# A change to a kernel

A Trainium2 kernel in raw Bass for eight cores. Each change is traced through the code before it is run; then its result is given, and at the end why.

## The inputs

The reference program's inputs, by name, type and shape, before any split over the cores:

~~~text
L0_attn_x: float32 [8, 2048, 1024]
L0_attn_time_decay: float32 [64]
L0_attn_time_first: float32 [64]
L0_attn_key_w: float32 [64, 1024]
L0_attn_value_w: float32 [64, 1024]
L0_attn_output_w: float32 [1024, 64]
L0_attn_time_shift_gates: float32 [1024]
L0_attn_ln_w: float32 [1024]
L0_attn_ln_b: float32 [1024]
L0_ffn_W1: float32 [4096, 1024]
L0_ffn_b1: float32 [4096]
L0_ffn_W2: float32 [1024, 4096]
L0_ffn_b2: float32 [1024]
L1_attn_W_x: float32 [2048, 1024]
L1_attn_b_x: float32 [2048]
L1_attn_W_dt: float32 [1024, 1024]
L1_attn_b_dt: float32 [1024]
L1_attn_A_log: float32 [1024]
L1_ffn_weight: float32 [1024, 1024]
~~~

## The kernel

This version passes the check below. Parts that the changes do not touch are left out, as marked.

~~~python
import contextlib
import numpy as np
import ml_dtypes
import concourse.bass as bass
import concourse.mybir as mybir
from concourse.bass_utils import run_bass_kernel_spmd
F32 = mybir.dt.float32
BF16 = mybir.dt.bfloat16
FP8 = mybir.dt.float8e4
I32 = mybir.dt.int32
Alu = mybir.AluOpType
Act = mybir.ActivationFunctionType
# ... lines 13 to 20 left out
B, S, D, N, FF = 8, 2048, 1024, 64, 4096
DC = D // 128
J = FF // 128
G = 4
GW = S // G
TT = GW // 128
class Chain:
    def __init__(self, sem):
        self.sem, self.n = sem, 0
    def __call__(self, ins):
        ins.then_inc(self.sem, 1)
        self.n += 1
        return self.n
def build_core():
    nc = bass.Bass("TRN2", target_bir_lowering=False)
    ins, outs = {}, {}
    def I(name, shape, dt=F32):
        ins[name] = nc.dram_tensor(name, shape, dt, kind="ExternalInput").ap()
        return ins[name]
    x_in = I("x", [S, D])
    xT = I("xT", [D, S])
    w1p = I("w1p", [128, J * 1024])
    w2p = I("w2p", [128, J * 1024])
    l1p = I("l1p", [128, 32 * 1024])
    kvt = I("kvt", [128, 2 * DC * N])
    owt = I("owt", [N, D])
# ... lines 47 to 52 left out
    outs["outT"] = nc.dram_tensor("outT", [D, S], F32, kind="ExternalOutput").ap()
    outT = outs["outT"]
    with contextlib.ExitStack() as EX:
        E = EX.enter_context
        fence = E(nc.sbuf_tensor("fence", [128, 212800], mybir.dt.uint8))
        BASE = 16512
        ZU = 1024
        XB = ZU + 32 * 4096
        Y = XB + 4 * 8192
        YT = Y + 8192
        YX = YT + 9 * 2048
        CB = YX + 3 * 2048 + 2 * 2048 + 2048 + 4096 + 2048
        HOLE = ZU + 31 * 4096 + 3072
        def at(name, off, shape, dt):
            return nc.alloc_sbuf_tensor_at(name, shape, dt, offset=BASE + off)
        w1all = at("w1f", ZU, [128, J * 1024], F32)
        w1f = [w1all[:, 1024 * p:1024 * (p + 1)] for p in range(J)]
        w1q = [at("w1q%d" % p, ZU + 4096 * p - 1024, [128, 1024], FP8) for p in range(J)]
        hq = [at("hq%d" % p, ZU + 4096 * p, [128, GW], BF16) for p in range(J)]
# ... lines 72 to 79 stand in the diff
        x1n = (at("x1n0", YT, [128, D], F32), at("x1n1", YT + 4 * 2048, [128, D], F32))
        xn1t = at("xn1tok", YT + 2 * 2048, [128, D], BF16)
        qt = at("qtok", YT + 3 * 2048, [128, D], BF16)
        xr = [at("xring%d" % k, YX + 2048 * k, [128, GW], F32) for k in range(3)]
        sg = [at("sgate%d" % k, YX + 3 * 2048 + 2048 * k, [128, GW], F32) for k in range(2)]
# ... lines 85 to 92 stand in the diff
        xs = [at("xs%d" % k, YX + 4096 + 1024 * k, [128, GW], BF16) for k in range(2)]
        mixt = [at("mixt%d" % k, YX + 6144 + 2048 * k, [128, GW], F32) for k in range(2)]
        sqx = [at("sqx%d" % k, YX + 10240 + 1024 * k, [128, GW], BF16) for k in range(2)]
        kvs = at("kvs", YX + 12288, [128, 2 * DC * N], F32)
        AT = {n: at("at_" + n, YT + 2048 * i, [N, GW], F32) for i, n in
              enumerate(("msq", "rs", "kr", "vr", "kv", "st"))}
        o = CB
        identb = at("identb", o, [128, 128], BF16)
# ... lines 101 to 106 left out
        absc = at("absc", o + 2176, [128, 80], F32)
        bst = at("bst", o + 2496, [128, 48], F32)
        mv = at("mv", o + 2688, [128, 8], F32)
        rs4 = at("rs4", o + 2720, [128, 8], F32)
# ... lines 111 to 114 left out
        b2v, b1v = vp[:, 32:40], vp[:, 40:72]
        tdv, tfv = vp[0:N, 72:73], vp[0:N, 73:74]
        bdt, bx = vp[:, 74:82], vp[:, 82:98]
        gsig, gsig1m, aneg, atmp = sm[:, 0:8], sm[:, 8:16], sm[:, 16:24], sm[:, 24:32]
# ... lines 119 to 126 left out
        ps = E(nc.psum_tensor("ps", [128, 4096], F32))
        def bank(b):
            return ps[:, 512 * b:512 * (b + 1)]
        def pair(b):
            return ps[:, 512 * b:512 * (b + 2)]
# ... lines 132 to 146 stand in the diff
        s_sum, s_scm, s_scd = sem("wsum"), sem("scale_mm"), sem("scale_ready")
        s_tw1, s_td1, s_tw, s_td = sem("w1_int"), sem("w1_tern"), sem("w_int"), sem("w_tern")
        s_f1, s_gelu, s_f2, s_silu = sem("ffn1_mm"), sem("gelu"), sem("ffn2_mm"), sem("ep_silu")
        s_o, s_t, s_x1, s_cast = sem("o_mm"), sem("ep_mul"), sem("ep_add"), sem("x1_bf")
        s_t1s, s_bn2, s_rs2, s_nm2 = sem("ln2_tr_stat"), sem("ln2_stat"), sem("ln2_rstd"), sem("ln2_nmr")
        s_t1, s_n1, s_n2, s_amx = sem("ln2_tr"), sem("ln2_norm"), sem("ln2_norm_bf"), sem("ln2_amax")
        s_q1, s_q2, s_dg, s_rho = sem("q_round"), sem("q_bf"), sem("rho_diag"), sem("rho_mm")
        s_t2, s_t3, s_e2, s_e3, s_rrow = sem("xn1_tr"), sem("q_tr"), sem("xn1_evac"), sem("q_evac"), sem("rho_row")
        s_l1 = sem("l1_mm")
        s_z, s_bt, s_ct, s_E, s_dA = sem("z_out"), sem("b_out"), sem("c_out"), sem("e_held"), sem("dta")
        s_cc = sem("c_min")
        s_ez, s_ln, s_alp, s_tanh, s_gate = sem("exp_z"), sem("dt_made"), sem("alpha"), sem("tanh_c"), sem("gate")
        s_v, s_h, s_abv, s_abh, s_y = sem("v_made"), sem("h_scan"), sem("abs_v"), sem("abs_h"), sem("y_made")
        s_c = sem("dve_chain")
# ... lines 161 to 171 stand in the diff
            c, w = b // 4, b % 4
            return 48 + (c, 8 + c, 16 + c, 24 + c)[w]
        def act_abs(i):
# ... lines 175 to 202 stand in the diff
                        e.wait_ge(s_td, q - 32 + 1)
                    elif q < 96:
                        if act_abs(q - 64):
                            e.wait_ge(s_absa, n_abs(q - 64, True))
# ... lines 207 to 209 left out
                        e.wait_ge(s_td, q - 64 + 1)
                i = r % 32
                src = (w2p if r < 64 else l1p)[:, i * 1024:(i + 1) * 1024]
                e.dma_start(out=stg[k][:], in_=src).then_inc(s_S[k], 16)
# ... lines 214 to 219 stand in the diff
                    m = e.matmul(ps[0:N, 128 + h:129 + h], kvs[:, h * 512 + c * N:h * 512 + (c + 1) * N], lnb[:, c:c + 1],
                                 start=(c == 0), stop=(c == DC - 1))
            m.then_inc(s_su, 1)
            e.wait_ge(s_d0, 1)
            for h in range(2):
                for c in range(DC):
# ... lines 226 to 246 stand in the diff
                    st, sp = c == 0, c == DC - 1
                    n = a * DC + c
                    e.wait_ge(s_xs, n + 1)
                    e.matmul(bank(kb)[0:N, :], kvp[:, c * N:(c + 1) * N], xs[n % 2][:], start=st, stop=sp)
                    e.matmul(bank(kb + 1)[0:N, :], kvp[:, 512 + c * N:512 + (c + 1) * N], xs[n % 2][:], start=st, stop=sp)
                    e.matmul(bank(kb + 2)[0:N, :], oned[:], xs[n % 2][:], start=st, stop=sp)
                    e.matmul(bank(kb + 3)[0:N, :], oned[:], sqx[n % 2][:], start=st, stop=sp)._wait_ge(s_sq, n + 1).then_inc(s_kvm, 1)
            def scale(b, n, k):
                e.matmul(ps[:, 512 * b:512 * b + 1], onesf[:], wsum[n], start=True, stop=True)._wait_ge(s_sum, k + 1).then_inc(s_scm, 1)
            scale(3, "w1", 0)
            def ffn1(g, p):
# ... lines 258 to 265 left out
                m.then_inc(s_f1, 1)
            def ffn2(g, c):
                b = 4 + c % 2
                if c >= 2:
                    e.wait_ge(s_silu, g * DC + c - 1)
                else:
                    e.wait_ge(s_gelu, (g + 1) * J)
                for j in range(J):
                    m = e.matmul(bank(b), w2q[j][:, c * 128:(c + 1) * 128], hq[j][:], start=(j == 0), stop=(j == J - 1))
                m.then_inc(s_f2, 1)
            def omm(g, c, b):
                i = g * DC + c
                e.wait_ge(s_silu, i + 1)
                if c >= 2 and g:
                    e.wait_ge(s_t, i - 1)
                e.matmul(bank(b), owb[:, c * 128:(c + 1) * 128], states[:, g * GW:(g + 1) * GW], start=True, stop=True).then_inc(s_o, 1)
# ... lines 282 to 299 left out
            def tr_stat(g, tt):
# ... lines 301 to 303 left out
                if tt == 0:
                    e.wait_ge(s_cast, (g + 1) * DC)
                    e.wait_ge(s_t, (g + 1) * DC)
# ... lines 307 to 319 left out
            def tr_back(g, tt, q):
                if q:
                    e.wait_ge(s_e2, 4 * g + tt + 1)
                elif tt:
                    e.wait_ge(s_e3, 4 * g + tt)
                src = qt if q else xn1t
                e.wait_ge(s_q2 if q else s_n2, 4 * g + tt + 1)
                for c in range(DC):
                    m = e.matmul(ps[:, 3072 + 128 * c:3072 + 128 * (c + 1)], src[:, c * 128:(c + 1) * 128], identb[:],
                                 start=True, stop=True)
                m.then_inc(s_t3 if q else s_t2, 1)
                if q:
                    e.matmul(ps[:, 1536 + 128 * tt:1536 + 128 * (tt + 1)], onesf[:], diag[:], start=True, stop=True)._wait_ge(
                        s_dg, 4 * g + tt + 1).then_inc(s_rho, 1)
            def ln2_at(g, p):
                if 4 <= p < 8:
# ... lines 336 to 345 stand in the diff
            scale(3, "w2", 1)
            e.wait_ge(s_scd, 2)
            for j in range(J):
                e.wait_ge(s_td, j + 1)
                if j == 0:
                    e.wait_ge(s_gelu, J)
                for c in range(DC):
                    m = e.matmul(bank(c), w2q[j][:, c * 128:(c + 1) * 128], hq[j][:], start=(j == 0), stop=(j == J - 1))
                    if j == J - 1:
# ... lines 355 to 361 stand in the diff
                    ln2_at(g - 1, p)
                    if g == 1 and p < 3:
                        e.wait_ge(s_t, p + 1)
                    if g == 3 and p == 0:
                        e.wait_ge(s_xback, 16)
# ... lines 367 to 372 stand in the diff
                        scale(4, WN[k], k)
                        e.wait_ge(s_scd, k + 1)
                e.wait_ge(s_e3, 4 * g)
                e.wait_ge(s_rrow, g)
                e.wait_ge(s_gelu, (g + 1) * J)
                for c in range(DC):
                    if c >= 2:
                        omm(g, c - 2, 6 + c % 2)
# ... lines 381 to 383 left out
                omm(g, 7, 7)
            for p in range(J):
                ln2_at(G - 1, p)
            e.wait_ge(s_e3, 4 * G)
            e.wait_ge(s_rrow, G)
            for c in range(DC):
                l1(G - 1, c)
        @blk.vector
        def _(e):
            e.memset(c_eps, 1e-5)
# ... lines 394 to 399 stand in the diff
            n = dv(e.tensor_scalar(netf, etf, -1.0, None, Alu.mult)._wait_ge(s_a0, 6))
            e.tensor_copy(bvv, ps[0:N, 129:130])._wait_ge(s_su, 1)
            e.wait_ge(s_c, n)
            e.tensor_mul(ekb, netf, ps[0:N, 128:129])
            for c in range(DC):
                for h in range(2):
# ... lines 406 to 412 stand in the diff
                for h in range(2):
# ... lines 414 to 456 stand in the diff
                    s_mt, n + 1).then_inc(s_xs, 1)
            def post(a, st):
                kb = 4 * (a % 2)
                if st == 0:
# ... lines 461 to 463 left out
                    e.tensor_sub(AT["rs"][:], bank(kb + 3)[0:N, :], AT["msq"][:])._wait_ge(s_am, 4 * a + 1).then_inc(s_dp, 1)
                elif st == 1:
                    if a:
                        e.wait_ge(s_dp, 4 * a - 1)
                    e.tensor_mul(AT["kr"][:], bank(kb)[0:N, :], AT["rs"][:])._wait_ge(s_am, 4 * a + 3).then_inc(s_dp, 1)
                    n = dv(e.tensor_mul(AT["vr"][:], bank(kb + 1)[0:N, :], AT["rs"][:]))
                    return n
                elif st == 2:
                    e.wait_ge(s_c, dv.n)
                    e.scalar_tensor_tensor(AT["kv"][:], AT["vr"][:], bvv, AT["kr"][:], Alu.add, Alu.mult)._wait_ge(
                        s_am, 4 * a + 4).then_inc(s_dp, 1)
                    if a:
                        e.wait_ge(s_stb, a)
                        n = dv(e.tensor_copy(stc, AT["st"][:, GW - 1:GW]))
# ... lines 478 to 488 stand in the diff
            def scale(n, k, src, numel, eps, op1):
                m = dv(e.tensor_reduce(wsum[n], src, AxX, Alu.add))
                e.wait_ge(s_c, m)
                e.nop().then_inc(s_sum, 1)
                return lambda b: scale2(n, k, b, numel, eps, op1)
            def scale2(n, k, b, numel, eps, op1):
                m = dv(e.tensor_scalar(wscl[n], ps[:, 512 * b:512 * b + 1], 1.0 / numel, eps, Alu.mult, op1)._wait_ge(s_scm, k + 1))
                e.reciprocal(wrec[n], wscl[n])._wait_ge(s_c, m).then_inc(s_scd, 1)
# ... lines 497 to 503 left out
            def clip(T):
                r = 32 + T if T < 32 else 64 + T
                dst = w2q[T] if T < 32 else l1q[T - 32]
                e.tensor_scalar(dst[:], stg[s_slot(r)].bitcast(I32)[:], 1.0, -1.0, Alu.min, Alu.max, saturate=False)._wait_ge(
                    s_tw, T + 1).then_inc(s_td, 1)
            def absw(col, r, s):
                e.tensor_reduce(absc[:, col:col + 1], stg[s_slot(r)][:], AxX, Alu.add, apply_absolute_value=True)._wait_ge(
                    s_S[s_slot(r)], s_cnt(r)).then_inc(s, 1)
            for p in range(J):
                clip1(p)
                if p in (1, 3, 5):
                    post(G - 1, (p - 1) // 2)
                absw(16 + p, p, s_abs2)
            e.wait_ge(s_abs2, 32)
            scale("w2", 1, absc[:, 16:48], D * FF, 1e-8, Alu.max)(3)
            for T in range(32):
# ... lines 520 to 530 stand in the diff
                if k:
                    e.wait_ge(s_alp, k)
                e.wait_ge(s_rrow, g + 1)
                e.scalar_tensor_tensor(L["z"][:], bank(0), wscl["dt"], rrow[:], Alu.mult, Alu.mult)._wait_ge(s_l1, 4 * k + 1).then_inc(s_z, 1)
                e.scalar_tensor_tensor(L["bu"][:], bank(1), wscl["x"], rrow[:], Alu.mult, Alu.mult)._wait_ge(s_l1, 4 * k + 2).then_inc(s_bt, 1)
                n = dv(e.tensor_scalar(L["bu"][:], L["bu"][:], bx[:, c:c + 1], 5.0, Alu.add, Alu.min)._wait_ge(s_bt, k + 1))
                if k >= 2:
                    e.wait_ge(s_acc[k % 2], 16 * (k // 2))
                e.scalar_tensor_tensor(cb[:], bank(2), wscl["x"], rrow[:], Alu.mult, Alu.mult)._wait_ge(s_l1, 4 * k + 3).then_inc(s_ct, 1)
                e.tensor_scalar(cb[:], cb[:], bx[:, 8 + c:9 + c], 5.0, Alu.add, Alu.min)._wait_ge(s_ct, k + 1).then_inc(s_cc, 1)
                e.tensor_scalar(L["z"][:], L["z"][:], E_LO, E_HI, Alu.max, Alu.min)._wait_ge(s_ez, k + 1).then_inc(s_E, 1)
                return n
            def l1_rec_a(g, c, n):
                k = g * DC + c
                e.tensor_scalar(L["al"][:], L["z"][:], aneg[:, c:c + 1], -10.0, Alu.mult, Alu.max)._wait_ge(s_ln, k + 1).then_inc(s_dA, 1)
                e.wait_ge(s_c, n)
                return dv(e.scalar_tensor_tensor(L["bu"][:], L["bu"][:], -5.0, L["z"][:], Alu.max, Alu.mult))
            def l1_rec_b(g, c, n):
                k = g * DC + c
                e.wait_ge(s_c, n)
                e.tensor_mul(L["v"][:], L["al"][:], L["bu"][:])._wait_ge(s_alp, k + 1).then_inc(s_v, 1)
                if k:
                    e.wait_ge(s_y, k)
                e.tensor_tensor_scan(L["h"][:], L["al"][:], L["v"][:], hcar[:, c:c + 1] if g else 0.0, Alu.mult, Alu.add)._wait_ge(
# ... lines 555 to 557 left out
            def l1_tail(g, c, n):
# ... lines 559 to 561 left out
                m = dv(e.scalar_tensor_tensor(L["ha"][:], L["ha"][:], P_MIN, L["v"][:], Alu.max, Alu.max)._wait_ge(s_abh, k + 1))
                e.wait_ge(s_c, m)
                m = dv(e.tensor_tensor_scan(L["ha"][:], L["al"][:], L["ha"][:], mcar[:, c:c + 1] if g else 1.0, Alu.mult, Alu.is_ge))
# ... lines 565 to 568 left out
                m2 = dv(e.scalar_tensor_tensor(cb[:], cb[:], -T5, L["h"][:], Alu.max, Alu.mult)._wait_ge(s_tanh, k + 1))
                e.wait_ge(s_c, m2)
                m2 = dv(e.tensor_mul(cb[:], cb[:], L["ha"][:]))
                if g < G - 1:
                    e.tensor_copy(mcar[:, c:c + 1], L["ha"][:, GW - 1:GW])
                e.wait_ge(s_c, m2)
                e.tensor_mul(cb[:], cb[:], L["gt"][:])._wait_ge(s_gate, k + 1).then_inc(s_y, 1)
            def stat2(g, tt):
                b = 4 + 2 * (tt % 2)
                e.bn_stats(bst[:, 12 * tt:12 * tt + 6], bank(b))._wait_ge(s_t1s, 4 * g + tt + 1)
# ... lines 579 to 581 left out
                e.bn_aggr(mv[:, 2 * tt:2 * tt + 2], bst[:, 12 * tt:12 * tt + 12])._wait_ge(s_c, n).then_inc(s_bn2, 1)
# ... lines 583 to 588 left out
            def amax2(g, tt):
# ... lines 590 to 592 left out
                n = dv(e.tensor_reduce(amx[:, 4 * tt:4 * tt + 1], x1n[tt % 2][:], AxX, Alu.max, apply_absolute_value=True)._wait_ge(s_n1, i + 1))
                n = dv(e.tensor_scalar(amx[:, 4 * tt:4 * tt + 1], amx[:, 4 * tt:4 * tt + 1], 1e-5, None, Alu.max)._wait_ge(s_c, n))
                n = dv(e.reciprocal(amx[:, 4 * tt + 1:4 * tt + 2], amx[:, 4 * tt:4 * tt + 1])._wait_ge(s_c, n))
# ... lines 596 to 600 left out
            def quant2(g, tt):
# ... lines 602 to 604 left out
                e.tensor_scalar(qt[:], x1n[tt % 2][:], M23, None, Alu.subtract)._wait_ge(s_q1, i + 1).then_inc(s_q2, 1)
# ... lines 606 to 621 left out
            for g in range(1, G + 1):
# ... lines 623 to 633 left out
                if g == 1:
                    e.wait_ge(s_absa, 8)
# ... lines 636 to 659 left out
        def _(e):
            e.wait_ge(s_const, 80)
            e.activation(gsig, tsg, Act.Sigmoid).then_inc(s_a0, 1)
            e.activation(atmp, alog, Act.Abs).then_inc(s_a0, 1)
            e.activation(atmp, atmp, Act.Exp, scale=-1.0)._wait_ge(s_a0, 2).then_inc(s_a0, 1)
            e.activation(atmp, atmp, Act.Ln, bias=1.0)._wait_ge(s_a0, 3).then_inc(s_a0, 1)
            e.activation(wv, tdv, Act.Exp).then_inc(s_a0, 1)
            e.activation(etf, tfv, Act.Exp).then_inc(s_a0, 1)
            def abs1(i):
                if i == 0:
                    e.wait_ge(s_ow, 1)
# ... lines 671 to 683 stand in the diff
                e.wait_ge(s_nm, q + 1)
                for u in range(2):
# ... lines 686 to 697 stand in the diff
                    if a:
                        e.wait_ge(s_dp, 4 * a - 3)
                    e.activation(AT["msq"][:], bank(kb + 2)[0:N, :], Act.Square)._wait_ge(s_kvm, DC * (a + 1)).then_inc(s_am, 1)
                elif st == 1:
                    e.activation(AT["rs"][:], AT["rs"][:], Act.Ln, bias=c_eps[0:N, :])._wait_ge(s_dp, 4 * a + 1).then_inc(s_am, 1)
                    e.activation(AT["rs"][:], AT["rs"][:], Act.Exp, scale=-0.5)._wait_ge(s_am, 4 * a + 2).then_inc(s_am, 1)
                elif st == 2:
# ... lines 705 to 711 stand in the diff
                    post(a - 1, c // 2)
# ... lines 713 to 719 stand in the diff
                abs1(i1)
                i1 += 1
            post(G - 1, 0)
            def tern1(p):
                e.activation(w1f[p].bitcast(I32), w1f[p], Act.Copy, scale=wrec["w1"]).then_inc(s_tw1, 1)
            def tern(T):
                r = 32 + T if T < 32 else 64 + T
                k = s_slot(r)
                nm = "w2" if T < 32 else l1_kind(T - 32)
                e.activation(stg[k].bitcast(I32)[:], stg[k][:], Act.Copy, scale=wrec[nm])._wait_ge(s_S[k], s_cnt(r)).then_inc(s_tw, 1)
            def gelu(g, p):
                q = g * J + p
                if g and p == 0:
                    e.wait_ge(s_f2, g * DC)
                e.activation(hq[p][:], bank(p % 3), Act.Gelu, bias=b1v[:, p:p + 1])._wait_ge(s_f1, q + 1).then_inc(s_gelu, 1)
# ... lines 735 to 737 left out
            for p in range(J):
                if p + 2 < J:
                    tern1(p + 2)
                if p in (1, 3, 5):
                    post(G - 1, (p + 1) // 2)
                gelu(0, p)
            e.wait_ge(s_scd, 2)
            for T in range(32):
# ... lines 746 to 762 stand in the diff
                vv = mv.rearrange("p (k two) -> p k two", two=2)
                e.activation(rs4[:, 0:4], vv[:, :, 1], Act.Ln, bias=c_eps).then_inc(s_rs2, 1)
                e.activation(rs4[:, 0:4], rs4[:, 0:4], Act.Exp, scale=-0.5)._wait_ge(s_rs2, 2 * g + 1).then_inc(s_rs2, 1)
            def norm2(g, tt):
                i = 4 * g + tt
                if tt == 0:
# ... lines 769 to 774 stand in the diff
                e.activation(x1n[tt % 2][:], pair(4), Act.Identity, scale=rs4[:, tt:tt + 1], bias=rs4[:, 4 + tt:5 + tt])._wait_ge(
                    s_t1, i + 1).then_inc(s_n1, 1)
                if i:
                    e.wait_ge(s_t2, i)
                e.activation(xn1t[:], pair(4), Act.Identity, scale=rs4[:, tt:tt + 1], bias=rs4[:, 4 + tt:5 + tt]).then_inc(s_n2, 1)
            def qround(g, tt):
                i = 4 * g + tt
                e.activation(x1n[tt % 2][:], x1n[tt % 2][:], Act.Identity, scale=amx[:, 4 * tt + 1:4 * tt + 2], bias=c_m23)._wait_ge(
                    s_amx, i + 1).then_inc(s_q1, 1)
            def back(g, tt, q):
                i = 4 * g + tt
                dst = X[QS[g]] if q else X[g]
                if q and tt == 0 and g == 0:
# ... lines 788 to 795 stand in the diff
                if p >= 9 and (p - 9) % 4 == 0 and (p - 9) // 4 < TT:
                    norm2(g, (p - 9) // 4)
                if p >= 11 and (p - 11) % 4 == 0 and (p - 11) // 4 < TT:
                    qround(g, (p - 11) // 4)
                if p >= 12 and (p - 12) % 4 == 0 and (p - 12) // 4 < TT:
                    back(g, (p - 12) // 4, False)
                if p >= 15 and (p - 15) % 4 == 0 and (p - 15) // 4 < TT:
# ... lines 803 to 809 left out
            for g in range(1, G + 1):
                for p in range(J):
# ... lines 812 to 815 left out
                    if g > 1 and p == 3:
                        cast(g - 1, 7)
                    if g < G:
                        gelu(g, p)
# ... lines 820 to 825 stand in the diff
                    for b in range(4):
                        tern(32 + b)
                for s in range(DC):
                    k = (g - 1) * DC + s
                    e.activation(L["z"][:], L["z"][:], Act.Exp, bias=bdt[:, s:s + 1])._wait_ge(s_z, k + 1).then_inc(s_ez, 1)
# ... lines 831 to 833 left out
                    e.activation(L["z"][:], L["z"][:], Act.Ln, bias=1.0)._wait_ge(s_E, k + 1).then_inc(s_ln, 1)
                    e.activation(L["al"][:], L["al"][:], Act.Exp)._wait_ge(s_dA, k + 1).then_inc(s_alp, 1)
# ... lines 836 to 840 left out
                    e.activation(cbuf[k % 2][:], cbuf[k % 2][:], Act.Tanh)._wait_ge(s_cc, k + 1).then_inc(s_tanh, 1)
                    if k:
                        e.wait_ge(s_y, k)
                    e.activation(L["gt"][:], bank(3), Act.Silu, scale=wscl["f"])._wait_ge(s_l1, 4 * k + 4).then_inc(s_gate, 1)
                    e.activation(L["ha"][:], L["h"][:], Act.Abs)._wait_ge(s_h, k + 1).then_inc(s_abh, 1)
                    e.activation(L["v"][:], L["v"][:], Act.Abs).then_inc(s_abv, 1)
                    if g < G and s >= 3:
                        cast(g, s - 3)
                if g < G:
# ... lines 850 to 881 stand in the diff
                        add((g - 1) * DC + s - 1)
                    if g < G and s >= 2:
                        xstore(g * DC + s - 2)
                    if g < G and s >= 3:
                        xload(g * DC + s)
                if g == 1:
                    e.wait_ge(s_l1, 4 * DC)
                    e.dma_start(out=X[3][:], in_=xnsp).then_inc(s_xback, 16)
                add((g - 1) * DC + 7)
                if g < G:
                    xstore(g * DC + 6)
                    xstore(g * DC + 7)
                    for i in range(3):
# ... lines 895 to 902 stand in the diff
    def A(n):
        return np.asarray(inputs[n], f32)
    def blocks(w):
        o, i = w.shape
# ... lines 907 to 910 left out
    common = dict(
        w1p=np.ascontiguousarray(blocks(A("L0_ffn_W1")).reshape(128, -1)),
        w2p=np.ascontiguousarray(A("L0_ffn_W2").T.reshape(J, 128, D).transpose(1, 0, 2).reshape(128, -1)),
        l1p=np.ascontiguousarray(l1.reshape(128, -1)),
        kvt=np.ascontiguousarray(np.concatenate(kv, axis=1)),
        owt=np.ascontiguousarray(A("L0_attn_output_w").T),
# ... lines 917 to 940 left out
~~~

## The check

Each version is built for the chip and then run in the instruction-level simulator with its race detector on. The run must end, and the outputs must be finite and agree with the reference within bounds. A version can fail by a data race, a semaphore race, a deadlock, NaN or inf, wrong values, a read of memory that it has not written, or a refusal by the build. The simulator fills memory that was never written with NaN and refuses most reads of bytes that still belong to an earlier tile.

## Change 1, to the kernel above

~~~diff
--- before.py
+++ after.py
@@ -72,8 +72,8 @@
         w2q = [at("w2q%d" % p, ZU + 4096 * p + 1024, [128, 1024], FP8) for p in range(J)]
         l1q = [at("l1q%d" % p, ZU + 4096 * p + 2048, [128, 1024], FP8) for p in range(32)]
         X = [at("xslot%d" % g, XB + 8192 * g, [128, DC, GW], BF16) for g in range(G)]
-        SOFF = (Y, Y + 4096, YT + 6 * 2048)
-        stg = [at("stage%d" % k, SOFF[k], [128, 1024], F32) for k in range(3)]
+        SOFF = (Y, Y + 4096, YT + 6 * 2048, XB, XB + 4096)
+        stg = [at("stage%d" % k, SOFF[k], [128, 1024], F32) for k in range(5)]
         L = {n: at("l1_" + n, YT + 2048 * i, [128, GW], F32) for i, n in
              enumerate(("z", "bu", "v", "c0", "h", "ha", "al", "gt", "c1"))}
         cbuf = (L["c0"], L["c1"])
@@ -85,8 +85,9 @@
         rrow = at("rhorow", YX + 5 * 2048, [128, GW], F32)
         states = at("states", YX + 6 * 2048, [N, S], BF16)
         owb = at("owb", YX + 8 * 2048, [N, D], BF16)
-        xt = [at("xtile%d" % k, Y + 4096 * k, [128, D], F32) for k in range(5)]
+        xt = [at("xtile%d" % t, ZU + 4096 * (21 + t) if t < 11 else Y + 4096 * (t - 11), [128, D], F32) for t in range(16)]
         owf = at("owf", YT + 6 * 2048, [N, D], F32)
+        dump2 = at("absdump2", YX + 5 * 2048, [128, D], BF16)
         dump = at("absdump", YT + 6 * 2048, [128, 2048], BF16)
         kvp = at("kvp", YT + 8 * 2048, [128, 2 * DC * N], BF16)
         xtok = [at("xtok%d" % k, YX + 2048 * k, [128, D], BF16) for k in range(2)]
@@ -132,15 +133,15 @@
         def sem(name):
             return E(nc.semaphore(name))
         s_const, s_kvin, s_owin = sem("const_in"), sem("kv_in"), sem("ow_in")
-        s_xin = [sem("x_in%d" % k) for k in range(5)]
+        s_xin = [sem("x_in%d" % t) for t in range(16)]
         s_w1in = [sem("w1_in%d" % k) for k in range(8)]
-        s_S = [sem("stage_in%d" % k) for k in range(3)]
+        s_S = [sem("stage_in%d" % k) for k in range(5)]
         s_spill, s_xback = sem("xn_spilled"), sem("xn_back")
-        s_xr, s_xst = [sem("xr_in%d" % k) for k in range(3)], [sem("x1_out%d" % k) for k in range(3)]
+        s_xr, s_xst = [sem("xr_in%d" % k) for k in range(8)], [sem("x1_out%d" % k) for k in range(8)]
         s_acc = [sem("y_added%d" % k) for k in range(2)]
         s_a0, s_d0, s_su, s_ow = sem("act_setup"), sem("dve_setup"), sem("setup_mm"), sem("ow_cast")
         s_bn, s_rs, s_nm, s_xt = sem("ln1_stat"), sem("ln1_rstd"), sem("ln1_nmr"), sem("ln1_norm")
-        s_tp, s_ev = sem("ln1_tr"), sem("ln1_evac")
+        s_tp, s_ev, s_eva = sem("ln1_tr"), sem("ln1_evac_dve"), sem("ln1_evac_act")
         s_mt, s_xs, s_sq, s_kvm = sem("mix_half"), sem("mix_made"), sem("mix_sq"), sem("kv_mm")
         s_am, s_dp, s_stb = sem("attn_act"), sem("attn_dve"), sem("states_bf")
         s_ab1, s_abs2, s_absa, s_absd = sem("abs_w1"), sem("abs_w2"), sem("abs_l1_act"), sem("abs_l1_dve")
@@ -161,11 +162,13 @@
         dv = Chain(s_c)
         blk = E(nc.Block())
         def s_slot(r):
+            if 32 <= r < 64:
+                return (r - 32) % 5
             return r % 3 if r < 96 else r % 2
         def s_cnt(r):
             return 16 * len([q for q in range(r + 1) if s_slot(q) == s_slot(r)])
         def s_prev(r):
-            return max([q for q in range(r) if s_slot(q) == s_slot(r)])
+            return max([q for q in range(r) if s_slot(q) == s_slot(r)], default=-1)
         def l1_kind(b):
             return ("dt", "x", "x", "f")[b % 4]
         def l1_col(b):
@@ -175,28 +178,40 @@
             return i % 4 == 3
         def n_abs(i, act):
             return len([q for q in range(i + 1) if act_abs(q) == act])
+        def xk(i):
+            return i if i < 8 else (i - 8) % 3
+        def xrb(i):
+            return xr[xk(i)] if xk(i) < 3 else L[("z", "bu", "v", "c0", "h")[i - 3]]
+        def xr_cnt(i):
+            return 16 * len([q for q in range(i + 1) if xk(q) == xk(i)])
+        def sgb(i):
+            return (sg[0], sg[1], L["ha"], L["c1"])[i % 4] if i < 8 else sg[i % 2]
         QS = (3, 0, 1, 2)
         @blk.sync
         def _(e):
             for dst, src in ((identb, c_identb), (identf, c_ident), (onesf, c_ones), (oned, c_oned)):
                 e.dma_start(out=dst[:], in_=src).then_inc(s_const, 16)
             e.dma_start(out=vp[:, 0:98], in_=vpk).then_inc(s_const, 16)
-            e.dma_start(out=xt[0][:], in_=x_in[0:128, :]).then_inc(s_xin[0], 16)
-            e.dma_start(out=kvs[:], in_=kvt).then_inc(s_kvin, 16)
-            e.dma_start(out=owf[:], in_=owt).then_inc(s_owin, 16)
-            for t in range(1, 16):
-                if t >= 5:
-                    e.wait_ge(s_xt, t - 4)
-                e.dma_start(out=xt[t % 5][:], in_=x_in[t * 128:(t + 1) * 128, :]).then_inc(s_xin[t % 5], 16)
+            for t in range(16):
+                e.dma_start(out=xt[t][:], in_=x_in[t * 128:(t + 1) * 128, :]).then_inc(s_xin[t], 16)
+                if t == 7:
+                    e.dma_start(out=kvs[:], in_=kvt).then_inc(s_kvin, 16)
+                    e.dma_start(out=owf[:], in_=owt).then_inc(s_owin, 16)
+            for i in range(8):
+                if i >= 5:
+                    e.wait_ge(s_xt, 4 * i - 17)
+                e.dma_start(out=w1all[:, 4096 * i:4096 * (i + 1)], in_=w1p[:, i * 4096:(i + 1) * 4096]).then_inc(s_w1in[i], 16)
             for r in range(128):
                 k = s_slot(r)
-                if r < 3:
+                q = s_prev(r)
+                if q < 0:
                     if k == 2:
                         e.wait_ge(s_ab1, 16)
+                    elif k < 2:
+                        e.wait_ge(s_xt, 16)
                     else:
-                        e.wait_ge(s_xt, 16)
+                        e.wait_ge(s_f1, J)
                 else:
-                    q = s_prev(r)
                     if q < 32:
                         e.wait_ge(s_abs2, q + 1)
                     elif q < 64:
@@ -214,6 +229,18 @@
         @blk.tensor
         def _(e):
             e.wait_ge(s_const, 80)
+            for t in range(16):
+                if t >= 2:
+                    if t % 2 == 0:
+                        e.wait_ge(s_ev, t // 2)
+                    else:
+                        e.wait_ge(s_eva, t // 2)
+                e.wait_ge(s_xt, t + 1)
+                b = 4 + 2 * (t % 2)
+                for c in range(DC):
+                    m = e.matmul(ps[:, 512 * b + 128 * c:512 * b + 128 * (c + 1)], xtok[t % 2][:, c * 128:(c + 1) * 128], identb[:],
+                                 start=True, stop=True)
+                m.then_inc(s_tp, 1)
             e.wait_ge(s_kvin, 16)
             for h in range(2):
                 for c in range(DC):
@@ -226,21 +253,13 @@
                     m = e.matmul(ps[:, h * N:(h + 1) * N], onesf[:], kvs[:, h * 512 + c * N:h * 512 + (c + 1) * N],
                                  start=(c == 0), stop=(c == DC - 1))
             m.then_inc(s_su, 1)
-            for t in range(16):
-                if t >= 2:
-                    e.wait_ge(s_ev, t - 1)
-                e.wait_ge(s_xt, t + 1)
-                b = 4 + 2 * (t % 2)
-                for c in range(DC):
-                    m = e.matmul(ps[:, 512 * b + 128 * c:512 * b + 128 * (c + 1)], xtok[t % 2][:, c * 128:(c + 1) * 128], identb[:],
-                                 start=True, stop=True)
-                m.then_inc(s_tp, 1)
             for a in range(G):
                 kb = 4 * (a % 2)
                 if a >= 2:
                     e.wait_ge(s_dp, 4 * (a - 1))
                 elif a == 1:
-                    e.wait_ge(s_ev, 16)
+                    e.wait_ge(s_ev, 8)
+                    e.wait_ge(s_eva, 8)
                 else:
                     e.wait_ge(s_d0, 2)
                 for c in range(DC):
@@ -336,10 +355,10 @@
                     tr_stat(g, p - 4)
                 if p >= 10 and (p - 10) % 4 == 0 and (p - 10) // 4 < TT:
                     tr_norm(g, (p - 10) // 4)
-                if p >= 12 and (p - 12) % 4 == 0 and (p - 12) // 4 < TT:
-                    tr_back(g, (p - 12) // 4, False)
-                if p >= 15 and (p - 15) % 4 == 0 and (p - 15) // 4 < TT:
-                    tr_back(g, (p - 15) // 4, True)
+                if p >= 13 and (p - 13) % 4 == 0 and (p - 13) // 4 < TT:
+                    tr_back(g, (p - 13) // 4, False)
+                if p >= 16 and p % 4 == 0 and (p - 16) // 4 < TT:
+                    tr_back(g, (p - 16) // 4, True)
             e.wait_ge(s_scd, 1)
             for p in range(J):
                 ffn1(0, p)
@@ -355,7 +374,7 @@
                         m.then_inc(s_f2, 1)
             e.wait_ge(s_stb, G)
             e.wait_ge(s_ow, 1)
-            for c in range(DC):
+            for c in range(4):
                 omm(0, c, c)
             for g in range(1, G):
                 for p in range(J):
@@ -367,6 +386,9 @@
                     if g > 1 and p == 0:
                         e.wait_ge(s_gate, (g - 1) * DC)
                     ffn1(g, p)
+                    if g == 1 and p < 2:
+                        omm(0, 4 + 2 * p, 4 + 2 * p)
+                        omm(0, 5 + 2 * p, 5 + 2 * p)
                 if g == 1:
                     e.wait_ge(s_n2, 4)
                     for k in range(2, 5):
@@ -394,6 +416,33 @@
             e.memset(c_m23, M23)
             e.memset(zero, 0.0)
             e.wait_ge(s_const, 80)
+            def evac(t):
+                b = 4 + 2 * (t % 2)
+                g, tt = t // TT, t % TT
+                e.tensor_copy(X[g][:, :, tt * 128:(tt + 1) * 128], pair(b).rearrange("p (c t) -> p c t", t=128))._wait_ge(
+                    s_tp, t + 1).then_inc(s_ev, 1)
+            for q in range(8):
+                for u in range(2):
+                    t = 2 * q + u
+                    k = t % 4
+                    if t >= 4:
+                        e.wait_ge(s_bn, t - 3)
+                    e.bn_stats(bst[:, 12 * k:12 * k + 6], xt[t][:, 0:512])._wait_ge(s_xin[t], 16)
+                    n = dv(e.bn_stats(bst[:, 12 * k + 6:12 * k + 12], xt[t][:, 512:1024]))
+                    if t >= 4:
+                        e.wait_ge(s_xt, t - 3)
+                    e.bn_aggr(mv[:, 2 * k:2 * k + 2], bst[:, 12 * k:12 * k + 12])._wait_ge(s_c, n).then_inc(s_bn, 1)
+                kk = 2 * (q % 2)
+                e.wait_ge(s_bn, 2 * q + 2)
+                for u in range(2):
+                    m = e.scalar_tensor_tensor(rs4[:, 4 + kk + u:5 + kk + u], mv[:, 2 * (kk + u):2 * (kk + u) + 1], -1.0,
+                                               rs4[:, kk + u:kk + u + 1], Alu.mult, Alu.mult)._wait_ge(s_rs, 2 * q + 2)
+                m.then_inc(s_nm, 1)
+                if q:
+                    evac(2 * q - 2)
+                if q == 4:
+                    e.tensor_copy(owb[:], owf[:])._wait_ge(s_owin, 16).then_inc(s_ow, 1)
+            evac(14)
             e.tensor_scalar(gsig1m, gsig, 1.0, -1.0, Alu.subtract, Alu.mult)._wait_ge(s_a0, 1)
             n = dv(e.scalar_tensor_tensor(aneg, alog, 0.0, atmp, Alu.max, Alu.add)._wait_ge(s_a0, 4))
             e.tensor_scalar(aneg, aneg, -1.0, None, Alu.mult)._wait_ge(s_c, n)
@@ -406,7 +455,6 @@
                     m = e.tensor_scalar(kvs[:, h * 512 + c * N:h * 512 + (c + 1) * N], kvs[:, h * 512 + c * N:h * 512 + (c + 1) * N],
                                         lnw[:, c:c + 1], None, Alu.mult)
             m.then_inc(s_d0, 1)
-            e.tensor_copy(owb[:], owf[:])._wait_ge(s_owin, 16).then_inc(s_ow, 1)
             e.wait_ge(s_su, 2)
             e.wait_ge(s_d0, 1)
             for c in range(DC):
@@ -414,43 +462,11 @@
                     m = e.scalar_tensor_tensor(kvp[:, h * 512 + c * N:h * 512 + (c + 1) * N], ps[:, h * N:(h + 1) * N], -1.0 / D,
                                                kvs[:, h * 512 + c * N:h * 512 + (c + 1) * N], Alu.mult, Alu.add)
             m.then_inc(s_d0, 1)
-            def evac(t):
-                b = 4 + 2 * (t % 2)
-                g, tt = t // TT, t % TT
-                e.tensor_copy(X[g][:, :, tt * 128:(tt + 1) * 128], pair(b).rearrange("p (c t) -> p c t", t=128))._wait_ge(
-                    s_tp, t + 1).then_inc(s_ev, 1)
-            for q in range(8):
-                for u in range(2):
-                    t = 2 * q + u
-                    k = t % 4
-                    if t >= 4:
-                        e.wait_ge(s_bn, t - 3)
-                    e.bn_stats(bst[:, 12 * k:12 * k + 6], xt[t % 5][:, 0:512])._wait_ge(s_xin[t % 5], 16 * (t // 5 + 1))
-                    n = dv(e.bn_stats(bst[:, 12 * k + 6:12 * k + 12], xt[t % 5][:, 512:1024]))
-                    if t >= 4:
-                        e.wait_ge(s_xt, t - 3)
-                    e.bn_aggr(mv[:, 2 * k:2 * k + 2], bst[:, 12 * k:12 * k + 12])._wait_ge(s_c, n).then_inc(s_bn, 1)
-                if q:
-                    evac(2 * q - 2)
-                kk = 2 * (q % 2)
-                e.wait_ge(s_bn, 2 * q + 2)
-                for u in range(2):
-                    m = e.scalar_tensor_tensor(rs4[:, 4 + kk + u:5 + kk + u], mv[:, 2 * (kk + u):2 * (kk + u) + 1], -1.0,
-                                               rs4[:, kk + u:kk + u + 1], Alu.mult, Alu.mult)._wait_ge(s_rs, 2 * q + 2)
-                m.then_inc(s_nm, 1)
-                if q:
-                    evac(2 * q - 1)
-            evac(14)
-            evac(15)
-            def mix_a(n):
+            def mix_b(n):
                 a, c = n // DC, n % DC
                 if n == 0:
-                    e.wait_ge(s_ev, 16)
-                if n >= 2:
-                    e.wait_ge(s_xs, n - 1)
-                e.tensor_scalar(mixt[n % 2][:], X[(a + 2) % G][:, c, :], gsig[:, c:c + 1], None, Alu.mult).then_inc(s_mt, 1)
-            def mix_b(n):
-                a, c = n // DC, n % DC
+                    e.wait_ge(s_ev, 8)
+                    e.wait_ge(s_eva, 8)
                 if n >= 2:
                     e.wait_ge(s_kvm, n - 1)
                 e.scalar_tensor_tensor(xs[n % 2][:], X[a][:, c, :], gsig1m[:, c:c + 1], mixt[n % 2][:], Alu.mult, Alu.add)._wait_ge(
@@ -478,11 +494,8 @@
                         e.wait_ge(s_c, n)
                     e.tensor_tensor_scan(AT["st"][:], wv.broadcast_to([N, GW]), AT["kv"][:], stc if a else 0.0, Alu.mult, Alu.add)._wait_ge(
                         s_dp, 4 * a + 3).then_inc(s_dp, 1)
-            mix_a(0)
             for n in range(32):
                 a, c = n // DC, n % DC
-                if n + 1 < 32:
-                    mix_a(n + 1)
                 mix_b(n)
                 if a and c in (1, 3, 5):
                     post(a - 1, (c - 1) // 2)
@@ -520,11 +533,10 @@
                 clip(T)
             def ep(g, c, b):
                 i = g * DC + c
-                k = i % 3
                 e.wait_ge(s_o, i + 1)
-                e.tensor_mul(sg[i % 2][:], bank(b), sg[i % 2][:])._wait_ge(s_silu, i + 1).then_inc(s_t, 1)
-                e.wait_ge(s_xr[k], 16 * (i // 3 + 1))
-                e.tensor_add(xr[k][:], sg[i % 2][:], xr[k][:])._wait_ge(s_t, i + 1).then_inc(s_x1, 1)
+                e.tensor_mul(sgb(i)[:], bank(b), sgb(i)[:])._wait_ge(s_silu, i + 1).then_inc(s_t, 1)
+                e.wait_ge(s_xr[xk(i)], xr_cnt(i))
+                e.tensor_add(xrb(i)[:], sgb(i)[:], xrb(i)[:])._wait_ge(s_t, i + 1).then_inc(s_x1, 1)
             def l1_evac(g, c):
                 k = g * DC + c
                 cb = cbuf[k % 2]
@@ -671,13 +683,14 @@
                 else:
                     e.wait_ge(s_ab1, i)
                 e.activation(dump[:], w1all[:, 2048 * i:2048 * (i + 1)], Act.Abs, accum_out=absc[:, i:i + 1])._wait_ge(s_w1in[i // 2], 16).then_inc(s_ab1, 1)
-            def w1dma(i):
-                e.dma_start(out=w1all[:, 4096 * i:4096 * (i + 1)], in_=w1p[:, i * 4096:(i + 1) * 4096]).then_inc(s_w1in[i], 16)
+            def evac(t):
+                b = 4 + 2 * (t % 2)
+                g, tt = t // TT, t % TT
+                e.activation(X[g][:, :, tt * 128:(tt + 1) * 128], pair(b).rearrange("p (c t) -> p c t", t=128), Act.Copy)._wait_ge(
+                    s_tp, t + 1).then_inc(s_eva, 1)
             for q in range(8):
                 kk = 2 * (q % 2)
                 e.wait_ge(s_bn, 2 * q + 2)
-                if q >= 2:
-                    e.wait_ge(s_xt, 2 * q - 2)
                 vv = mv.rearrange("p (k two) -> p k two", two=2)
                 e.activation(rs4[:, kk:kk + 2], vv[:, kk:kk + 2, 1], Act.Ln, bias=c_eps).then_inc(s_rs, 1)
                 e.activation(rs4[:, kk:kk + 2], rs4[:, kk:kk + 2], Act.Exp, scale=-0.5)._wait_ge(s_rs, 2 * q + 1).then_inc(s_rs, 1)
@@ -686,12 +699,14 @@
                     t = 2 * q + u
                     if t >= 2:
                         e.wait_ge(s_tp, t - 1)
-                    e.activation(xtok[t % 2][:], xt[t % 5][:], Act.Identity, scale=rs4[:, kk + u:kk + u + 1],
+                    e.activation(xtok[t % 2][:], xt[t][:], Act.Identity, scale=rs4[:, kk + u:kk + u + 1],
                                  bias=rs4[:, 4 + kk + u:5 + kk + u])._wait_ge(s_rs, 2 * q + 2).then_inc(s_xt, 1)
-                w1dma(q)
-                if q >= 6:
-                    abs1(2 * (q - 6))
-                    abs1(2 * (q - 6) + 1)
+                if q:
+                    evac(2 * q - 1)
+                if q >= 5:
+                    abs1(2 * (q - 5))
+                    abs1(2 * (q - 5) + 1)
+            evac(15)
             def post(a, st):
                 kb = 4 * (a % 2)
                 if st == 0:
@@ -705,7 +720,7 @@
                     e.activation(AT["kr"][:], AT["kr"][:], Act.Exp, scale=netf, bias=ekb)._wait_ge(s_dp, 4 * a + 2).then_inc(s_am, 1)
                 else:
                     e.activation(states[:, a * GW:(a + 1) * GW], AT["st"][:], Act.Copy)._wait_ge(s_dp, 4 * a + 4).then_inc(s_stb, 1)
-            i1 = 4
+            i1 = 6
             for n in range(32):
                 a, c = n // DC, n % DC
                 if a and c in (0, 2, 4, 6):
@@ -713,7 +728,7 @@
                 if n >= 2:
                     e.wait_ge(s_kvm, n - 1)
                 e.activation(sqx[n % 2][:], xs[n % 2][:], Act.Square)._wait_ge(s_xs, n + 1).then_inc(s_sq, 1)
-                if n % 5 in (1, 3) and i1 < 16:
+                if n % 3 == 1 and i1 < 16:
                     abs1(i1)
                     i1 += 1
             while i1 < 16:
@@ -746,17 +761,19 @@
                 tern(T)
             def silu(g, c, b):
                 i = g * DC + c
-                if i >= 2:
+                if i >= 8:
                     e.wait_ge(s_x1, i - 1)
-                e.activation(sg[i % 2][:], bank(b), Act.Silu, bias=b2v[:, c:c + 1])._wait_ge(s_f2, i + 1).then_inc(s_silu, 1)
+                elif i >= 4:
+                    e.wait_ge(s_x1, i - 3)
+                e.activation(sgb(i)[:], bank(b), Act.Silu, bias=b2v[:, c:c + 1])._wait_ge(s_f2, i + 1).then_inc(s_silu, 1)
             def cast(g, c):
                 i = g * DC + c
-                e.activation(X[g][:, c, :], xr[i % 3][:], Act.Copy)._wait_ge(s_x1, i + 1).then_inc(s_cast, 1)
+                e.activation(X[g][:, c, :], xrb(i)[:], Act.Copy)._wait_ge(s_x1, i + 1).then_inc(s_cast, 1)
             def absa(i):
                 r = 64 + i
                 if i > 3:
                     e.wait_ge(s_absa, n_abs(i, True) - 1)
-                e.activation(qt[:], stg[s_slot(r)][:], Act.Abs, accum_out=absc[:, l1_col(i):l1_col(i) + 1])._wait_ge(
+                e.activation(dump2[:], stg[s_slot(r)][:], Act.Abs, accum_out=absc[:, l1_col(i):l1_col(i) + 1])._wait_ge(
                     s_S[s_slot(r)], s_cnt(r)).then_inc(s_absa, 1)
             def rstd2(g):
                 e.wait_ge(s_bn2, 4 * g + 4)
@@ -769,6 +786,9 @@
                     e.wait_ge(s_nm2, g + 1)
                     if g:
                         e.wait_ge(s_y, g * DC)
+                    else:
+                        for k in range(3, 8):
+                            e.wait_ge(s_xst[k], 16)
                     e.wait_ge(s_rs2, 2 * g + 2)
                 if i >= 2:
                     e.wait_ge(s_q2, i - 1)
@@ -788,8 +808,10 @@
                     e.wait_ge(s_spill, 16)
                 e.activation(dst[:, :, tt * 128:(tt + 1) * 128], pair(6).rearrange("p (c t) -> p c t", t=128), Act.Copy)._wait_ge(
                     s_t3 if q else s_t2, i + 1).then_inc(s_e3 if q else s_e2, 1)
-                if q and tt == TT - 1:
-                    e.activation(rrow[:], bank(3), Act.Copy)._wait_ge(s_rho, i + 1).then_inc(s_rrow, 1)
+            def rho_out(g):
+                if g == 0:
+                    e.wait_ge(s_absa, 8)
+                e.activation(rrow[:], bank(3), Act.Copy)._wait_ge(s_rho, 4 * g + 4).then_inc(s_rrow, 1)
             def ln2_at(g, p):
                 if p == 8:
                     rstd2(g)
@@ -820,6 +842,7 @@
                     if g == 1 and act_abs(p):
                         absa(p)
                     ln2_at(g - 1, p)
+                rho_out(g - 1)
                 if g == 1:
                     for k in range(2, 5):
                         e.wait_ge(s_scd, k + 1)
@@ -850,32 +873,43 @@
                     silu(g, 7, 5)
         @blk.gpsimd
         def _(e):
+            def mix_a(n):
+                a, c = n // DC, n % DC
+                if n >= 2:
+                    e.wait_ge(s_xs, n - 1)
+                e.tensor_scalar(mixt[n % 2][:], X[(a + 2) % G][:, c, :], gsig[:, c:c + 1], None, Alu.mult).then_inc(s_mt, 1)
             def xload(i):
                 if i >= G * DC:
                     return
-                g, c, k = i // DC, i % DC, i % 3
-                if i >= 3:
-                    e.wait_ge(s_cast, i - 2)
-                    e.wait_ge(s_xst[k], 16 * (i // 3))
-                e.dma_start(out=xr[k][:], in_=xT[c * 128:(c + 1) * 128, g * GW:(g + 1) * GW]).then_inc(s_xr[k], 16)
+                g, c = i // DC, i % DC
+                if i >= 8:
+                    q = max(q for q in range(i) if xk(q) == xk(i))
+                    e.wait_ge(s_cast, q + 1)
+                    e.wait_ge(s_xst[xk(i)], xr_cnt(q))
+                e.dma_start(out=xrb(i)[:], in_=xT[c * 128:(c + 1) * 128, g * GW:(g + 1) * GW]).then_inc(s_xr[xk(i)], 16)
             def xstore(i):
-                g, c, k = i // DC, i % DC, i % 3
-                e.dma_start(out=outT[c * 128:(c + 1) * 128, g * GW:(g + 1) * GW], in_=xr[k][:])._wait_ge(s_x1, i + 1).then_inc(s_xst[k], 16)
+                g, c = i // DC, i % DC
+                e.dma_start(out=outT[c * 128:(c + 1) * 128, g * GW:(g + 1) * GW], in_=xrb(i)[:])._wait_ge(s_x1, i + 1).then_inc(s_xst[xk(i)], 16)
             def add(k):
                 g, c = k // DC, k % DC
-                e.wait_ge(s_xst[k % 3], 16 * (k // 3 + 1))
+                e.wait_ge(s_xst[xk(k)], xr_cnt(k))
                 e.dma_start(out=outT[c * 128:(c + 1) * 128, g * GW:(g + 1) * GW], in_=cbuf[k % 2][:], accum_op=Alu.add)._wait_ge(
                     s_y, k + 1).then_inc(s_acc[k % 2], 16)
-            e.wait_ge(s_ev, 16)
+            e.wait_ge(s_a0, 1)
+            e.wait_ge(s_ev, 8)
+            e.wait_ge(s_eva, 8)
+            for n in range(32):
+                mix_a(n)
             e.wait_ge(s_xs, 32)
             e.dma_start(out=xnsp, in_=X[3][:]).then_inc(s_spill, 16)
             e.wait_ge(s_kvm, 32)
             e.wait_ge(s_stb, G)
-            for i in range(3):
+            for i in range(8):
                 xload(i)
             for i in range(DC):
                 xstore(i)
-                xload(i + 3)
+            for i in range(8, 11):
+                xload(i)
             for g in range(1, G + 1):
                 for s in range(DC):
                     if s >= 1:
@@ -895,8 +929,8 @@
                         xload((g + 1) * DC + i)
             for k in range(2):
                 e.wait_ge(s_acc[k], 16 * 16)
-            for k in range(3):
-                e.wait_ge(s_xst[k], 16 * len([i for i in range(32) if i % 3 == k]))
+            for k in range(8):
+                e.wait_ge(s_xst[k], 16 * len([i for i in range(32) if xk(i) == k]))
     return nc, ins, outs
 def _host_layout(inputs):
     f32 = np.float32
~~~

### Trace

1. Hunks in order.
 - Stage ring: 3 to 5 slots, the new ones at XB and XB+4096 (on X[0]).
 - `xt`: 16 separate tiles, `t<11` in w1f pages 21 to 31, the rest at Y. New `dump2` on the `rrow` bytes.
 - `s_xin` 16, `s_S` 5, `s_xr`/`s_xst` 8; new `s_eva`.
 - `s_slot`, `s_prev`, new `xk/xrb/xr_cnt/sgb`.
 - Sync: w1 loads move here from ACT; first-use waits by slot.
 - PE: LN1 transposes before setup; `omm(0,4..7)` moved after `ffn1(1,0)` and `ffn1(1,1)`; `tr_back` at p=13/16.
 - DVE: LN1 first, even evacs only, `owb` copy at q=4, `mix_a` removed.
 - ACT: odd evacs, `abs1` from q=5, a wait on `s_xt` removed, `dump2`, `rho_out` after the p loop.
 - GpSimd: `mix_a`, 8-deep xload/xstore.

2. Addresses: ZU=1024, XB=132096, Y=164864, YT=173056, YX=191488. xt[0] is at ZU+86016, and xt[10] ends at ZU+131072, exactly XB. xt[11..15] run from Y to YT+12288, where `owf` starts. No overlap with X, `owf` or `kvp` (YT+16384).

3. Can w1 chunks overwrite xt before it is read? Chunk i covers 16384 bytes from ZU+16384i. Chunk 5 (81920 to 98304) covers xt 0..2, and 4*5-17=3. Chunk 6 covers 3..6 with wait 7; chunk 7 covers 7..10 with wait 11. The normalising activation of t follows `s_rs`, hence `s_bn` and both bn_stats. `e.wait_ge(s_xt, 4 * i - 17)` is exact.

4. LN1 handshake. PE t=2 waits `s_ev` 1 (evac 0), t=3 waits `s_eva` 1 (evac 1), t=14 `s_ev` 7 (evac 12), t=15 `s_eva` 7 (evac 13). Is there a cycle? ACT at q=2 needs `s_tp` 3 and 4, so PE t=2 and 3, which need DVE evac(0) at q=1 and ACT evac(1) at the end of q=1. Both are earlier. DVE at q=2 needs `s_xt` 1 and 2, from ACT q=0. At q=7, t=15 needs `s_tp` 14, whose t=13 needs evac(11), done at ACT q=6. evac(14) and evac(15) close the loop. DVE reads banks 4,5 and ACT banks 6,7 while PE fills the other pair.

5. ACT lost `e.wait_ge(s_xt, 2 * q - 2)`, which guarded rewriting `rs4` columns read as scale at q-2. The remaining wait is `s_bn` 2q+2, and bn_aggr of t=2q+1 itself waits `s_xt` 2q-2. The order survives transitively.

6. `abs1(0)` at q=5 waits `s_ow` 1; DVE makes it at q=4, so the overlay of `dump` on `owf` holds. At q=5..7, i=0..5 need chunks 0..2, issued without waits. Then i1=6, and n%3==1 gives 11 trips for 10 items, with a while loop behind.

7. Setup after transposes: bank 0 only. kv group 0 (banks 0..3) waits `s_d0` 2; group 1 (banks 4..7) waits `s_ev` 8 and `s_eva` 8. `kvs` at YX+12288 and `owb` at YX+16384 are disjoint.

8. `mix_a` on GpSimd has SBUF operands only, so the bar on PSUM for that engine is respected. `gsig` is covered by `s_a0` 1, X by both evac counts. Rewriting `mixt[n%2]` waits `s_xs` n-1, so mix_b(n-2) has finished. The `mix_a(n)` result reaches DVE through `s_mt` n+1.

9. Stage ring. r=32,33,34 have predecessors 30,31,29. r=35 and 36 have none and wait `s_f1` 32: X[0] was last read by ffn1(0). r=37 follows 32 with `s_td` 1. r=64 (slot 1) follows 63 with `s_td` 32; r=65 follows 59 (28); r=66 follows 62 (31). Does waiting for ffn1 block w2's absolute sums? Those need only r<32. Can cast(0,c) land on X[0] while staged w2 is live? It needs `s_x1`, then omm, silu and ffn2, which waited for all clips.

10. xload 3..7 use z, bu, v, c0, h, that is YT+0..10239, over AT msq to kv. They wait `s_stb` 4, which follows `s_dp` 16, the last scan. sgb uses ha (old AT st, already copied to states) and c1 (old kvp, dead after `s_kvm` 32). Slot 2 at YT+12288..16383 touches neither.

11. Reuse after group 0: norm2(0,·) writes x1n0 (z,bu), xn1t (v), x1n1 (h,ha); quant2 writes qt (c0). norm2(0,0) waits `s_xst[3..7]` 16, so the stores have read them; each of those semaphores gets one increment of 16 in all. Casts and eps precede through `s_cast` 8 in tr_stat, then bn2 and nm2. The Trainium skill says a DMA has landed once its full 16 has arrived, which suits these waits. absa formerly wrote qt, which is now xrb(6); it writes `dump2` instead.

12. Ring from i=8: xk(8)=0, predecessor 0, waits `s_cast` 1 and `s_xst[0]` 16; xr_cnt(8)=32. At g=1, s=3, xload(11) follows xstore(8), issued at s=2. xload(16) has predecessor 13; xload(18) has 15, whose store was just issued. silu i=4 waits `s_x1` 1, i=8 waits 7, i=9 waits 8: every sg reuse is covered.

13. Moved omm: silu(0,4..7) need `s_x1` 1..4, from omm 0..3 ahead of ffn1(1,0). ffn1(1,0) waits `s_t` 1. omm 4..7 use banks 4..7, before tr_stat at p=4, which waits `s_t` 8. The ACT lines placing silu(0) and cast(0), and ffn1's own waits, are left out; the printed waits show no cycle.

14. tr_back shift: ACT back False at p=12 waits for PE p=13, before ffn1(13); PE reaching there needs only gelus already done if the bank wait follows `p%3`. back True at p=15 waits for PE p=16, which needs `s_e2` 1 and `s_q2` 1. PE p=17 then needs `s_e3` 1, given at ACT p=15. The last pair is ACT 27, PE 28, inside J=32. DVE's quant2 positions are left out.

15. rho_out: `dump2` shares bytes with rrow. rho_out(0) waits `s_absa` 8 and comes after p=31's absa. Bank 3 is not rewritten before L1, which waits `s_rrow` g.

16. Semaphores: 124 names, below the 256 on the core, of which some are reserved.

17. Weighing: no printed line fails. The riskiest new access is group 0's residual in L tiles under LN2 scratch, closed by `e.wait_ge(s_xst[k], 16)`; next is staging in X[0], closed by `e.wait_ge(s_f1, J)`. The remaining risk is a cycle through unseen ACT or DVE lines. The forecast is a pass.

Verdict before the run: it passes the check (chance of passing: 77 in 100).

### Result

The version passed the check. It also gave the right result on a Trainium2 chip.

## Why change 1 passed

A near version failed with a data race:

~~~text
RaceCondition: Single-core race (core 0)
WRITE(qtok_193) without proper synchronization with prior op READ(l1_c0_184) that updates x1_out6 to 16, but this WRITE only waited on x1_out6 >= 0. The prior op is SDMA packets on SWDGE queue 0 (qPoolDynamic) engines 0,1,2,3,4,5,6,7,8,9,10,11,12,13,14,15 (#15 on engine 0).
Prior Instruction I-7823 :  PL DMACopy wait:S[ep_add]>=7 out=[dt.float32@outT_set+1572864:[[2048, 128], [1, 512]]] in=[dt.float32@l1_c0_184_set:[[512, 128], [1, 512]]] queue=qPoolDynamic mode=Copy oob_is_err=True cce_op=AluOpType.bypass single_packet=False ant_dge_precooked=False  update:S[x1_out6]+=16
[cut]
~~~

From that version to this one:

~~~diff
--- before.py
+++ after.py
@@ -88,4 +88,5 @@
         xt = [at("xtile%d" % t, ZU + 4096 * (21 + t) if t < 11 else Y + 4096 * (t - 11), [128, D], F32) for t in range(16)]
         owf = at("owf", YT + 6 * 2048, [N, D], F32)
+        dump2 = at("absdump2", YX + 5 * 2048, [128, D], BF16)
         dump = at("absdump", YT + 6 * 2048, [128, 2048], BF16)
         kvp = at("kvp", YT + 8 * 2048, [128, 2 * DC * N], BF16)
@@ -773,5 +774,5 @@
                 if i > 3:
                     e.wait_ge(s_absa, n_abs(i, True) - 1)
-                e.activation(qt[:], stg[s_slot(r)][:], Act.Abs, accum_out=absc[:, l1_col(i):l1_col(i) + 1])._wait_ge(
+                e.activation(dump2[:], stg[s_slot(r)][:], Act.Abs, accum_out=absc[:, l1_col(i):l1_col(i) + 1])._wait_ge(
                     s_S[s_slot(r)], s_cnt(r)).then_inc(s_absa, 1)
             def rstd2(g):
@@ -786,4 +787,7 @@
                     if g:
                         e.wait_ge(s_y, g * DC)
+                    else:
+                        for k in range(3, 8):
+                            e.wait_ge(s_xst[k], 16)
                     e.wait_ge(s_rs2, 2 * g + 2)
                 if i >= 2:
@@ -805,6 +809,8 @@
                 e.activation(dst[:, :, tt * 128:(tt + 1) * 128], pair(6).rearrange("p (c t) -> p c t", t=128), Act.Copy)._wait_ge(
                     s_t3 if q else s_t2, i + 1).then_inc(s_e3 if q else s_e2, 1)
-                if q and tt == TT - 1:
-                    e.activation(rrow[:], bank(3), Act.Copy)._wait_ge(s_rho, i + 1).then_inc(s_rrow, 1)
+            def rho_out(g):
+                if g == 0:
+                    e.wait_ge(s_absa, 8)
+                e.activation(rrow[:], bank(3), Act.Copy)._wait_ge(s_rho, 4 * g + 4).then_inc(s_rrow, 1)
             def ln2_at(g, p):
                 if p == 8:
@@ -837,4 +843,5 @@
                         absa(p)
                     ln2_at(g - 1, p)
+                rho_out(g - 1)
                 if g == 1:
                     for k in range(2, 5):
~~~

Group 0's residual tiles 3 to 7 now sit in LN2 scratch. `xrb(6)` is `L["c0"]`, at YT+6144, the same 2048 bytes per partition as `qt`. The store `xstore(6)` reads them while ACT goes on.

Two changes keep this safe. `absa` now dumps into `dump2`. And `norm2(0, 0)` runs `e.wait_ge(s_xst[k], 16)` for k 3 to 7 before anything overwrites z, bu, v, c0 and h; quant2's `qt` write follows it through `s_n1`, `s_amx` and `s_q1`.

The message matches: I-7823 stores `l1_c0` at offset 1572864 = 6·128·2048, thus i=6, and the WRITE of `qtok` "only waited on x1_out6 >= 0". The part of the message shown does not name the writing instruction. It is likely `absa`, whose first ACT trip is p=3, ahead of `norm2` at p=9. Without the added waits, no printed wait orders quant2's write after that store either.

In the kernel before the change no residual made `qt` unsafe as a dump: residuals lived only in `xr`, at YX.

The deciding rule is that a compute engine that rewrites a DMA's source must be ordered after that DMA's completion, here by a wait for its completion semaphore's full 16: the message asks for that count, and the Trainium skill's DMA page says that only the full 16 means that all data has landed. `dump2` overlays `rrow`, so `rho_out(0)` waits `s_absa` 8 after the last dump.

The trace in hindsight. Step 11 decided it: it put `xrb(6)` on `qt`, named the move of the dump to `dump2`, and found the waits on `s_xst[3..7]`. Step 15 closed the new overlay on `rrow`. Step 13 rested partly on left-out ACT lines placing silu and cast, and on ffn1's own waits. Step 14 rested on an assumed bank wait and on unprinted quant2 positions. The pass settles the step 13 and 14 doubts about a cycle; the chip run gave the right result as well.

To carry over. When a DMA's source buffer is moved onto scratch bytes, list every later compute-engine writer of those bytes under every name, dump outputs included, and check that each is ordered after that store's completion, here its full 16.
